# A change to a kernel

A Trainium2 kernel in raw Bass for eight cores. Each change is traced through the code before it is run; then its result is given, and at the end why.

## The inputs

From the reference program:

~~~python
kernel_name = 'mk_seq_postln_d1_jaxref_4096_a33fb0'
def setup_inputs(seed: int = 0):
    np.random.seed(seed)
    _w = jnp.asarray
    def _L0_attn_setup():
        import jax, jax.numpy as jnp
        import numpy as np
        BH = 32
        BW = 32
        key = jax.random.key(seed)
        k1, k2, k3, k4 = jax.random.split(key, 4)
        B, S, K, N = (2, 2048, 4096, 4096)
        data = jax.random.normal(k1, (B, S, K), dtype=jnp.float32)
        weight = jax.random.normal(k2, (N, K), dtype=jnp.float32) * 0.02
        bias = jax.random.normal(k3, (N,), dtype=jnp.float32) * 0.02
        Nb, Kb = (N // BH, K // BW)
        block_on = jax.random.uniform(k4, (Nb, Kb)) < 0.3
        mask = jnp.repeat(jnp.repeat(block_on, BH, axis=0), BW, axis=1).astype(jnp.int32)
        return {'data': data, 'mask': mask, 'weight': weight, 'bias': bias}
    _L0_attn_in = _L0_attn_setup()
    def _L0_ffn_setup():
        import jax, jax.numpy as jnp
        import numpy as np
        E = 8
        R = 16
        TOP_K = 2
        SCALING = 32.0 / 16.0
        D_IN = 4096
        D_OUT = 4096
        key = jax.random.key(seed)
        ks = jax.random.split(key, 6)
        x = jax.random.normal(ks[0], (4, 2048, D_IN), jnp.float32)
        Wb = jax.random.normal(ks[1], (D_OUT, D_IN), jnp.float32) * 0.02
        bias = jax.random.normal(ks[2], (D_OUT,), jnp.float32) * 0.02
        Wr = jax.random.normal(ks[3], (E, D_IN), jnp.float32) * 0.01
        A = jax.random.normal(ks[4], (E, R, D_IN), jnp.float32) * (1.0 / np.sqrt(D_IN))
        Bm = jax.random.normal(ks[5], (E, D_OUT, R), jnp.float32) * 0.01
        return {'x': x, 'Wb': Wb, 'bias': bias, 'Wr': Wr, 'A': A, 'Bm': Bm}
    _L0_ffn_in = _L0_ffn_setup()
    _d = {
        "L0_attn_data": _L0_attn_in["data"],
        "L0_attn_mask": _L0_attn_in["mask"],
        "L0_attn_weight": _L0_attn_in["weight"],
        "L0_attn_bias": _L0_attn_in["bias"],
        "L0_ffn_Wb": _L0_ffn_in["Wb"],
        "L0_ffn_bias": _L0_ffn_in["bias"],
        "L0_ffn_Wr": _L0_ffn_in["Wr"],
        "L0_ffn_A": _L0_ffn_in["A"],
        "L0_ffn_Bm": _L0_ffn_in["Bm"],
    }
    _x0 = _d["L0_attn_data"]
    _d["L0_attn_data"] = jax.random.normal(jax.random.fold_in(jax.random.key(seed), 1), (4, 4096, 4096), dtype=_x0.dtype)
    del _x0
    return _d
~~~

## The kernel

This version passes the check below. Parts that the changes do not touch are left out, as marked.

~~~python
import contextlib
import numpy as np
import ml_dtypes
import concourse.bass as bass
import concourse.mybir as mybir
from concourse.bass_utils import run_bass_kernel_spmd
F32 = mybir.dt.float32
BF16 = mybir.dt.bfloat16
I32 = mybir.dt.int32
AX = mybir.AxisListType.X
ALU = mybir.AluOpType
AF = mybir.ActivationFunctionType
BF = ml_dtypes.bfloat16
D = 4096
KT = D // 128
T = 2048
TW = 512
NTC = T // TW
E = 8
R = 16
ER = E * R
EPS = 1e-5
NCORES = 8
NW = 4
WT = KT + 1
NB = 4
NST = 4
NXR = 4
NSQ = 2
NO = 4
GRP = 4
DIR = 4
def make_units():
    u = [(0, n, tc) for tc in range(4) for n in range(GRP)]
    u += [(0, n, tc) for n in range(GRP, KT - GRP) for tc in range(4)]
    u += [(0, n, tc) for tc in (0, 1) for n in range(KT - GRP, KT)]
    u += [(0, n, tc) for n in range(KT - GRP, KT) for tc in (2, 3)]
    u += [(1, n, tc) for tc in (0, 1) for n in range(GRP)]
    u += [(1, n, tc) for n in range(GRP, KT) for tc in (0, 1)]
    u += [(2, n, tc) for n in range(KT - DIR) for tc in (2, 3)]
    return u
UNITS = make_units()
NO_OF = {u: i + 1 for i, u in enumerate(UNITS)}
L1_UNITS = 128
STATS_AT = (117, 126, 137, 148, 195, 212)
STATS_KT = {126: 8, 212: 28}
SUM_AT = {4 * n - 4: n for n in range(GRP, KT - GRP)}
SUM_AT.update({107: KT - 4, 109: KT - 3, 111: KT - 2, 113: KT - 1})
CLEAR_AT = {4 * n - 2: n for n in range(GRP + 1, KT - GRP)}
CLEAR_AT[12] = GRP
CLEAR_AT.update({108: KT - 4, 110: KT - 3, 112: KT - 2, 114: KT - 1})
LOW_RANK_AT = {165: 2, 172: 3}
NORM_AT = {}
# ... lines 54 to 59 left out
    NORM_AT.setdefault((126, 126, 126, 127, 127, 128, 128)[_p], []
                       ).append((1, _p))
for _p in range(11, 16):
    NORM_AT.setdefault((129, 129, 129, 130, 130)[_p - 11], []).append((1, _p))
POOL_SUMS = [i for i in range(117, 137) if i not in (129, 133)]
L2A_END = 192
NUNITS = len(UNITS)
BLOCKS = 8
GROUPS = 8 * BLOCKS
TURNS = 7
NPS = 8
P2 = 2 * (KT - DIR)
def tile_no(ph, n):
    return ph * KT + n
FIFTH = GRP
EXTRA = 3 * KT - DIR - 1
QT = 4
QW = KT // QT
SLOT, PREV, LOADS = {}, {}, {}
for _i in range(3 * KT):
    if _i in (FIFTH, EXTRA):
        SLOT[_i] = NW + (_i == FIFTH)
    elif _i >= 3 * KT - DIR:
        SLOT[_i] = _i - (3 * KT - DIR)
    else:
        SLOT[_i] = (_i - (_i > FIFTH)) % NW
    _same = [_j for _j in range(_i) if SLOT[_j] == SLOT[_i]]
    PREV[_i] = _same[-1] if _same else None
    LOADS[_i] = len([_j for _j in _same if _j > FIFTH]) + 1
def masked(n, part=QT - 1):
    return QT * n + part + 1 if n <= FIFTH else QT * (FIFTH + 1) + n - FIFTH
LAST_OF_TILE = {}
for _i, (_ph, _n, _tc) in enumerate(UNITS):
    LAST_OF_TILE[tile_no(_ph, _n)] = _i + 1
def build_program():
    nc = bass.Bass("TRN2", target_bir_lowering=False,
                   dynamic_dma_scratch_size=8192)
    def dram_in(name, shape, dt=F32):
        return nc.dram_tensor(name, shape, dt, kind="ExternalInput").ap()
    xk = dram_in("xk", [NTC, 8, 128, 4 * TW])
    mask = dram_in("mask", [KT, 128, 4096], I32)
    w0 = dram_in("w0", [KT, 128, KT * 128])
# ... lines 102 to 107 left out
    out = nc.dram_tensor("out", [2, KT, 128, TW], F32,
                         kind="ExternalOutput").ap()
    outt = nc.dram_tensor("outt", [BLOCKS, 128, D], F32, kind="ExternalOutput").ap()
    rdr = nc.dram_tensor("rdr", [NTC, KT, 128, TW], BF16, kind="Internal").ap()
    udr = nc.dram_tensor("udr", [2, KT, 128, TW], BF16, kind="Internal").ap()
# ... lines 113 to 119 left out
    with contextlib.ExitStack() as st:
        sem = lambda name: st.enter_context(nc.semaphore(name))
        sbuf = lambda name, shape, dt: st.enter_context(
            nc.sbuf_tensor(name, shape, dt))
        psum = lambda name: st.enter_context(
            nc.psum_tensor(name, [128, 512], F32))
        X = sbuf("X", [128, NTC * KT * TW], BF16)
        wall = sbuf("wt", [128, NW * WT * 128], BF16)
        wt = [wall[:, i * WT * 128:(i + 1) * WT * 128] for i in range(NW)]
        wtok = wall[:, :].rearrange("p (i c) -> p i c", c=WT * 128)
        ovA = sbuf("ovA", [128, 4096], BF16)
        ovB = sbuf("ovB", [128, 4096], BF16)
        mstg = [ovA[:, i * 2048:(i + 1) * 2048] for i in range(2)]
        at = ovA[:, :]
        ostg = [ovA[:, i * 1024:(i + 1) * 1024].bitcast(F32) for i in range(NO)]
        xres = [ovB[:, i * TW:(i + 1) * TW] for i in range(NXR)]
        g_t = ovB[:, 0:2048]
        wx = ovB[:, 2048:2560]
        wnx = ovB[:, 2560:3072]
        lorax = ovB[:, 3072:3200]
        tail = X[:, BLOCKS * (KT - DIR) * 128:2 * KT * TW]
        pstg = [tail[:, i * TW:(i + 1) * TW] for i in range(NPS)]
        stg = [sbuf(f"stg{i}", [128, TW], BF16) for i in range(NST)]
        S1 = sbuf("S1", [128, T], F32)
        S2 = sbuf("S2", [128, T], F32)
        sq = [sbuf(f"sq{i}", [128, TW], F32) for i in range(NSQ)]
        ln = sbuf("ln", [128, 4 * TW], F32)
        tmp = ln[:, 0:2 * TW]
        rstd = ln[:, 2 * TW:3 * TW]
        nmr = ln[:, 3 * TW:4 * TW]
        wfifth = ln[:, :].bitcast(BF16)
        lgT = sbuf("lgT", [128, TW], F32)
        ident = sbuf("ident", [128, 128], BF16)
        onesf = sbuf("onesf", [128, 128], F32)
        sel = sbuf("sel", [128, E], F32)
        bat = sbuf("bat", [128, KT], F32)
# ... lines 156 to 165 left out
        wv = sbuf("wv", [128, 4 * E], F32)
        smr = sbuf("smr", [128, 4], F32)
        rsr = sbuf("rsr", [128, 4], F32)
        wn = sbuf("wn", [128, 4 * E], BF16)
        mt = sbuf("mt", [128, 8], F32)
        vt = sbuf("vt", [128, 8], F32)
        rt = sbuf("rt", [128, 8], F32)
        nmt = sbuf("nmt", [128, 8], F32)
        ex = sbuf("ex", [128, 8], F32)
        rs = sbuf("rs", [128, 8], F32)
        rq = sbuf("rq", [128, 8], F32)
        tsum = sbuf("tsum", [128, 16], F32)
        biasl = tmp[:, 0:TW]
        yb = [tmp[:, TW:2 * TW], lgT[:, :]]
        pm = [psum(f"pm{i}") for i in range(NB)]
        ph_ = psum("ph")
        plog = psum("plog")
        pstA = psum("pstA")
        pstB = psum("pstB")
        HEAD = NTC * GRP
        side = [ph_, plog, pstA, pstB]
        def bank_of(i):
            if i < HEAD and (i // GRP) % 2:
                return side[i % NB]
            return pm[i % NB]
        def bank_user(i):
            return max(0, i - 7) if i < HEAD + NB else i - NB + 1
        def xt(tc, kt):
            o = (tc * KT + kt) * TW
            return X[:, o:o + TW]
        def wblk(i, kt):
            if i == EXTRA:
                return lorax if kt == KT else ovA[:, kt * 128:(kt + 1) * 128]
            if i == FIFTH:
                return wfifth[:, kt * 128:(kt + 1) * 128]
            return wt[SLOT[i]][:, kt * 128:(kt + 1) * 128]
        NOT_ = 12
        sums4 = [S[:, j * TW:(j + 1) * TW] for S in (S1, S2) for j in (0, 1)]
        def fstage(g):
            r = g % NOT_
            if r < 4:
                return tail[:, 2 * r * TW:2 * (r + 1) * TW].bitcast(F32)
            if r < 8:
                return ostg[r - 4]
            return sums4[r - 8]
        def xpiece(tc, p):
            o = (tc * KT + 4 * p) * TW
            return X[:, o:o + 4 * TW]
# ... lines 214 to 230 left out
        s_evict = sem("s_evict")
        s_s1 = sem("s_s1")
        s_sq = sem("s_sq")
        s_s2 = sem("s_s2")
        s_st = sem("s_st")
        s_msq = sem("s_msq")
        s_var = sem("s_var")
# ... lines 238 to 246 left out
        s_wn = sem("s_wn")
        s_wexp = sem("s_wexp")
        s_wx = sem("s_wx")
        s_g = sem("s_g")
        s_fin = sem("s_fin")
        s_tp = [sem(f"s_tp{i}") for i in range(NPS)]
        s_fa = sem("s_fa")
        s_fv = sem("s_fv")
        s_nmt = sem("s_nmt")
        s_ot = [sem(f"s_ot{i}") for i in range(NOT_)]
        s_bl = sem("s_bl")
        s_bq = sem("s_bq")
        s_ts = sem("s_ts")
        s_v = sem("s_v")
        block = st.enter_context(nc.Block())
        WB = (KT - DIR) * 128
        def ytok(b, n, tiles):
            o = b * WB + n * 128
            return X[:, o:o + tiles * 128]
        def p2_slot(i):
            k = i - (NUNITS - P2)
            return pstg[k % NPS]
        def acc(b):
            return pm[b % 2]
        @block.gpsimd
        def _(g):
            def load_mask(n):
                for h in range(2):
                    k = 2 * n + h
                    if k >= 2:
                        g.wait_ge(s_mred, k - 1)
                    g.dma_start(mstg[h], mask[n, :, h * 2048:(h + 1) * 2048]
                                ).then_inc(s_mask[h], 16)
            def load_w(ph, n):
                i = tile_no(ph, n)
                if i == EXTRA:
# ... lines 283 to 286 left out
                    g.dma_start(lorax, wb[n, :, KT * 128:WT * 128]
                                ).then_inc(s_w[NW], 16)
                    return
                if PREV[i] is not None:
                    g.wait_ge(s_unit, LAST_OF_TILE[PREV[i]])
                if ph == 0:
                    g.dma_start(wt[SLOT[i]][:, 0:KT * 128], w0[n, :, :]
                                ).then_inc(s_w[SLOT[i]], 16)
                else:
                    g.dma_start(wt[SLOT[i]][:, :], wb[n, :, :]
                                ).then_inc(s_w[SLOT[i]], 16)
            def load_parts(n):
                dst = wfifth if n == FIFTH else wt[SLOT[n]]
                for k in range(QT):
                    c = slice(k * QW * 128, (k + 1) * QW * 128)
                    g.dma_start(dst[:, c], w0[n, :, c]).then_inc(s_wq[n][k], 16)
            def load_x(tc, p):
                g.dma_start(xpiece(tc, p), xk[tc, p, :, :]
                            ).then_inc(s_x[tc][p], 16)
# ... lines 306 to 330 left out
            g.dma_start(wrt[:, 0:KT * E], wr).then_inc(s_wr, 16)
            def sums(no):
                ph, n, tc = UNITS[no - 1]
                sl = slice(tc * TW, (tc + 1) * TW)
                g.wait_ge(s_evict, no)
                g.wait_ge(s_s1, no - 1)
                g.tensor_tensor(S1[:, sl], S1[:, sl],
                                stg[(no - 1) % NST][:, :], ALU.add
                                ).then_inc(s_s1, 1)
                g.wait_ge(s_sq, no)
                g.wait_ge(s_s2, no - 1)
                g.tensor_tensor(S2[:, sl], S2[:, sl],
                                sq[(no - 1) % NSQ][:, :], ALU.add
                                ).then_inc(s_s2, 1)
            done = 0
            for no in POOL_SUMS:
# ... lines 347 to 350 left out
            for i in range(done, 2 * KT - DIR):
                load_w(1 + i // KT, i % KT)
            g.wait_ge(s_x1, NTC * 16)
            g.dma_start(biasl, bl).then_inc(s_bl, 16)
            for i in sorted(range(3 * KT - DIR, 3 * KT), key=PREV.get):
                load_w(2, i - 2 * KT)
        @block.sync
        def _(sy):
# ... lines 359 to 361 left out
            sy.dma_start(ident[:, :], identc).then_inc(s_const[2], 16)
            sy.dma_start(onesf[:, :], onesc).then_inc(s_const[3], 16)
            sy.dma_start(sel[:, :], selc).then_inc(s_const[4], 16)
            def reload(tc):
                sy.wait_ge(s_evict, NO_OF[(0, KT - 1, tc)])
                for p in range(8):
                    for kt in range(4 * p, 4 * p + 4):
                        i = NO_OF[(0, kt, tc)] - 1
                        sy.wait_ge(s_spill[i % NST], 16 * (i // NST + 1))
                    sy.dma_start(
                        xpiece(tc, p).rearrange("p (k t) -> p k t", t=TW),
                        rdr[tc, 4 * p:4 * p + 4, :, :].transpose([1, 0, 2])
                    ).then_inc(s_r[tc % 2][p], 16)
# ... lines 375 to 393 left out
            def fetch(k):
                i = NO_OF[(1, k % KT, k // KT)] - 1
                sy.wait_ge(s_spill[i % NST], 16 * (i // NST + 1))
                if k >= NST:
                    sy.wait_ge(s_fin, k - NST + 1)
                else:
                    sy.wait_ge(s_spill[k % NST], 16 * (L2A_END // NST))
                    sy.wait_ge(s_s1, L2A_END)
                    sy.wait_ge(s_sq, L2A_END)
                sy.dma_start(stg[k % NST][:, :], udr[k // KT, k % KT, :, :]
                             ).then_inc(s_urel[k % NST], 16)
            def store(j):
                sy.wait_ge(s_fin, j + 1)
                sy.dma_start(out[j // KT, j % KT, :, :], ostg[j % NO]
                             ).then_inc(s_out[j % NO], 16)
# ... lines 409 to 411 left out
            for i in range(NUNITS - P2, NUNITS):
                _ph, n, tc = UNITS[i]
                sy.wait_ge(s_evict, i + 1)
                for j in range(4):
                    sy.dma_start_transpose(
                        ytok(4 * (tc - 2) + j, n, 1),
                        p2_slot(i)[:, j * 128:(j + 1) * 128]
                    ).then_inc(s_tp[(i - (NUNITS - P2)) % NPS], 16)
                if 196 <= i + 1 <= 211 or 213 <= i + 1 <= 228:
                    for j in (fin, fin + 1):
# ... lines 422 to 432 left out
            for r in range(NOT_):
                sy.wait_ge(s_ot[r], 16 * len(range(r, GROUPS, NOT_)))
        @block.tensor
        def _(t):
            def stats(k, tc):
                last = NO_OF[(0 if k < 4 else 1 if tc < 2 else 2, KT - 1, tc)]
                t.wait_ge(s_s1, last)
                t.wait_ge(s_s2, last)
                if k == 0:
                    t.wait_ge(s_const[3], 16)
# ... lines 443 to 448 left out
                t.matmul(pstB[:, :], onesf[:, :], S2[:, tc * TW:(tc + 1) * TW],
                         start=True, stop=True).then_inc(s_st, 1)
            def low_rank(tc):
                if tc == 0:
                    t.wait_ge(s_at, 16)
                    t.wait_ge(s_wr, 16)
                else:
                    t.wait_ge(s_g, tc)
                for kt in range(KT):
                    if kt % 2 == 0:
                        t.wait_ge(s_x1, tc * 16 + kt // 2 + 1)
                    mm = t.matmul(ph_[:, :], at[:, kt * ER:(kt + 1) * ER],
                                  xt(tc, kt), start=(kt == 0),
                                  stop=(kt == KT - 1))
                mm.then_inc(s_h, 1)
                for kt in range(KT):
                    j = kt % 4
                    mm = t.matmul(plog[32 * j:32 * j + 32, :],
                                  wrt[:, kt * E:kt * E + 32], xt(tc, kt),
                                  start=(kt < 4), stop=(kt >= KT - 4))
                mm.then_inc(s_lg, 1)
            def by_token(tc):
                if tc == 0:
                    t.wait_ge(s_const[4], 16)
                t.wait_ge(s_lgc, tc + 1)
                for b in range(4):
                    mm = t.matmul(plog[:, b * E:(b + 1) * E],
                                  lgT[:, b * 128:(b + 1) * 128], sel[:, :],
                                  start=True, stop=True)
                mm.then_inc(s_tok, 1)
            def expand(tc):
                if tc == 0:
                    t.wait_ge(s_const[2], 16)
                t.wait_ge(s_wn, tc + 1)
                for b in range(4):
                    mm = t.matmul(plog[:, b * 128:(b + 1) * 128],
                                  wnx[:, b * ER:(b + 1) * ER], ident[:, :],
                                  start=True, stop=True)
                mm.then_inc(s_wexp, 1)
            def lora(i):
                ph, n, tc = UNITS[i]
                t.matmul(pm[i % NB][:, :], wblk(tile_no(ph, n), KT),
                         g_t[:, tc * TW:(tc + 1) * TW],
                         start=False, stop=True).then_inc(s_unit, 1)
            def token_sums():
                t.wait_ge(s_s1, NUNITS)
                t.wait_ge(s_s2, NUNITS)
                for b in range(BLOCKS):
                    o = 2 * TW + b * 128
                    t.matmul(plog[:, b:b + 1], S1[:, o:o + 128], onesf[:, 0:1],
                             start=True, stop=True)
                    mm = t.matmul(plog[:, 8 + b:9 + b], S2[:, o:o + 128],
                                  onesf[:, 0:1], start=True, stop=True)
                mm.then_inc(s_st, 1)
            for tc in range(NTC):
                steps = [((0, 1, 2, 3), range(8))]
                if tc == 0:
                    steps = [((0, 1), range(3)), ((2,), range(3)),
                             ((3,), range(3)), ((0, 1, 2, 3), range(3, 8))]
                for tiles, pieces in steps:
                    for p in pieces:
                        if 0 in tiles:
                            t.wait_ge(s_x[tc][p], 16)
                        for n in tiles:
                            i = tc * GRP + n
                            if tc == 0:
                                t.wait_ge(s_wm, masked(n, 4 * p // QW))
                            if p == 0 and bank_user(i):
                                t.wait_ge(s_evict, bank_user(i))
                            for kt in range(4 * p, 4 * p + 4):
                                mm = t.matmul(
                                    bank_of(i)[:, :],
                                    wt[n][:, kt * 128:(kt + 1) * 128],
                                    xt(tc, kt), start=(kt == 0),
                                    stop=(kt == KT - 1))
                            if p == 7:
                                mm.then_inc(s_unit, 1)
            routed = None
            for i, (ph, n, tc) in enumerate(UNITS):
                if i < HEAD:
                    continue
                if ph == 1 and n == 0:
                    low_rank(tc)
                    routed = (tc, i)
# ... lines 533 to 543 left out
                for kt in range(KT):
# ... lines 545 to 549 left out
                    if routed and i == routed[1] and kt == 16:
                        by_token(routed[0])
                    if routed and i == routed[1] + 1 and kt == 8:
                        expand(routed[0])
                    if i + 1 in STATS_AT and kt == STATS_KT.get(i + 1, 16):
                        k = STATS_AT.index(i + 1)
                        stats(k, k % 4)
                if ph == 0:
                    mm.then_inc(s_unit, 1)
                elif ph == 1 and n == 0:
                    pass
                elif ph == 1 and n == 1 and routed[1] == i - 1:
                    t.wait_ge(s_g, tc + 1)
                    lora(i - 1)
                    lora(i)
                else:
                    if (ph, n) == (2, 0):
                        t.wait_ge(s_g, tc + 1)
                    lora(i)
            for j in range(3 * KT - DIR, 3 * KT):
                t.wait_ge(s_w[SLOT[j]], 16 * LOADS[j])
            for b in range(BLOCKS):
                tc, o = 2 + b // 4, (b % 4) * 128
                t.wait_ge(s_evict, NUNITS - NB + 1 + b if b < 2
                          else NUNITS + b - 1)
                for kt in range(KT):
                    t.matmul(acc(b)[:, :], xt(tc, kt)[:, o:o + 128],
                             wtok[:, :, kt * 128:(kt + 1) * 128],
                             start=(kt == 0), stop=False)
                    if b == 0 and kt == 16:
                        token_sums()
                for j in range(DIR):
                    t.matmul(acc(b)[:, j * 128:(j + 1) * 128],
                             xt(tc, KT - DIR + j)[:, o:o + 128], ident[:, :],
                             start=False, stop=False)
                t.matmul(acc(b)[:, :], g_t[:, tc * TW + o:tc * TW + o + 128],
                         wtok[:, :, KT * 128:WT * 128],
                         start=False, stop=True).then_inc(s_unit, 1)
        @block.vector
        def _(v):
            vn = [0]
            def step(inst):
                inst.then_inc(s_v, 1)
                vn[0] += 1
                v.wait_ge(s_v, vn[0])
            def sum_mask(n):
                for h in range(2):
                    v.wait_ge(s_mask[h], 16 * (n + 1))
                    v.tensor_reduce(
                        bs[:, 2 * h:2 * h + 2].unsqueeze(2),
                        mstg[h].rearrange("p (b e) -> p b e", e=1024),
                        AX, ALU.add).then_inc(s_mred, 1)
                v.wait_ge(s_mred, 2 * n + 2)
                step(v.tensor_scalar(q[n % 2][:, :], bs[:, :], 0.0, None,
                                     ALU.is_gt))
            def clear_weights(n):
                tile = wfifth if n == FIFTH else wt[SLOT[n]]
                parts = QT if n <= FIFTH else 1
                for k in range(parts):
                    if n <= FIFTH:
                        v.wait_ge(s_wq[n][k], 16)
                    else:
                        v.wait_ge(s_w[SLOT[n]], 16 * LOADS[n])
                    size = KT * 128 // parts
                    w = tile[:, k * size:(k + 1) * size].rearrange(
                        "p (k m) -> p k m", m=128)
                    for b in range(4):
                        wsl = w[:, :, b * 32:(b + 1) * 32]
                        mm = v.tensor_scalar(wsl, wsl, q[n % 2][:, b:b + 1],
                                             None, ALU.mult)
                        if b < 3:
                            mm.then_inc(s_v, 1)
                            vn[0] += 1
                        else:
                            v.wait_ge(s_v, vn[0])
                            mm.then_inc(s_wm, 1)
            def evict(i):
                ph, n, tc = UNITS[i]
                bank = bank_of(i)[:, :]
                sqr = sq[i % NSQ][:, :]
                v.wait_ge(s_unit, i + 1)
                if ph == 2:
                    k = i - (NUNITS - P2)
                    dst = p2_slot(i)
                    if k >= NPS:
                        v.wait_ge(s_sq, i - NPS + 1)
                        v.wait_ge(s_tp[k % NPS], 64 * (k // NPS))
                else:
                    dst = stg[i % NST][:, :]
                    if i >= NST:
                        v.wait_ge(s_s1, i - NST + 1)
                        v.wait_ge(s_sq, i - NST + 1)
                        v.wait_ge(s_spill[i % NST], 16 * (i // NST))
                if ph == 0:
                    v.wait_ge(s_xres[i % NXR], 64 * (i // NXR + 1))
                    v.scalar_tensor_tensor(
                        dst, bank, bat[:, n:n + 1], xres[i % NXR],
                        ALU.add, ALU.add).then_inc(s_evict, 1)
                else:
                    v.scalar_tensor_tensor(
                        dst, bank, bft[:, n:n + 1], xt(tc, n),
                        ALU.add, ALU.add).then_inc(s_evict, 1)
                sl = slice(tc * TW, (tc + 1) * TW)
                if i + 1 in POOL_SUMS:
                    return
                v.wait_ge(s_evict, i + 1)
                v.wait_ge(s_s1, i)
                if n == 0:
                    v.tensor_copy(S1[:, sl], dst).then_inc(s_s1, 1)
                else:
                    v.tensor_tensor(S1[:, sl], S1[:, sl], dst,
                                    ALU.add).then_inc(s_s1, 1)
                v.wait_ge(s_sq, i + 1)
                v.wait_ge(s_s2, i)
                if n == 0:
                    v.tensor_copy(S2[:, sl], sqr).then_inc(s_s2, 1)
                else:
                    v.tensor_tensor(S2[:, sl], S2[:, sl], sqr,
                                    ALU.add).then_inc(s_s2, 1)
            def moments(k):
                v.wait_ge(s_msq, k + 1)
                step(v.scalar_tensor_tensor(rstd[:, :], pstB[:, :], 1.0 / D,
                                            nmr[:, :], ALU.mult,
                                            ALU.subtract))
                v.tensor_scalar(rstd[:, :], rstd[:, :], 0.0, EPS,
                                ALU.max, ALU.add).then_inc(s_var, 1)
                v.wait_ge(s_rstd, k + 1)
                step(v.scalar_tensor_tensor(pstA[:, :], pstA[:, :], 1.0 / D,
                                            rstd[:, :], ALU.mult, ALU.mult))
            def normalise(tc, p):
                if p % 2 == 0:
# ... lines 681 to 692 left out
            def copy_logits(tc):
                v.wait_ge(s_lg, tc + 1)
                if tc:
                    v.wait_ge(s_tok, tc)
                v.tensor_copy(lgT[:, :], plog[:, :]).then_inc(s_lgc, 1)
            def route(tc):
                v.wait_ge(s_tok, tc + 1)
# ... lines 700 to 715 left out
                v.wait_ge(s_exp, tc + 1)
                step(v.tensor_tensor(wv[:, :], exr[:, :], msk[:, :], ALU.mult))
                step(v.reduce_sum(smr[:, :].unsqueeze(2), wv3, axis=AX))
                step(v.reciprocal(rsr[:, :], smr[:, :]))
                step(v.scalar_tensor_tensor(
                    wn[:, :].rearrange("p (b e) -> p b e", e=E), wv3, 2.0,
                    wide(rsr), ALU.mult, ALU.mult))
                if tc:
                    v.wait_ge(s_wexp, tc)
# ... lines 725 to 728 left out
            def weigh(tc):
                v.wait_ge(s_wx, tc + 1)
                v.wait_ge(s_h, tc + 1)
                v.tensor_tensor(g_t[:, tc * TW:(tc + 1) * TW], ph_[:, :], wx,
                                ALU.mult).then_inc(s_g, 1)
            def final(j):
                v.wait_ge(s_urel[j % NST], 16 * (j // NST + 1))
                src = stg[j % NST][:, :]
                dst = ostg[j % NO]
                if j == 0:
                    v.wait_ge(s_h, 4)
                if j >= NO:
                    v.wait_ge(s_out[j % NO], 16 * (j // NO))
                step(v.tensor_tensor(dst, src, pstB[:, :], ALU.mult))
                v.tensor_tensor(dst, dst, pstA[:, :],
                                ALU.subtract).then_inc(s_fin, 1)
            def block_evict(b):
                no = NUNITS + 1 + b
                v.wait_ge(s_unit, no)
                if b == 0:
                    v.wait_ge(s_bl, 16)
                v.scalar_tensor_tensor(yb[b % 2], acc(b)[:, :], 1.0, biasl,
                                       ALU.mult, ALU.add,
                                       accum_out=rs[:, b:b + 1]
                                       ).then_inc(s_evict, 1)
                v.wait_ge(s_evict, no)
            def block_moments(b):
                c = slice(b, b + 1)
                step(v.tensor_scalar(nmt[:, c], rs[:, c], -1.0 / D, tsum[:, c],
                                     ALU.mult, ALU.add))
                step(v.scalar_tensor_tensor(ex[:, c], nmt[:, c], nmt[:, c],
                                            tsum[:, 8 + b:9 + b], ALU.mult,
                                            ALU.subtract))
                v.wait_ge(s_bq, b + 1)
                v.tensor_scalar(vt[:, c], rq[:, c], ex[:, c], EPS,
                                ALU.subtract, ALU.max).then_inc(s_var, 1)
            def finish(g):
                b = g // 8
                v.wait_ge(s_rstd, 7 + b)
                if g >= NOT_:
                    v.wait_ge(s_ot[g % NOT_], 16 * (g // NOT_))
                src = ytok(b, 4 * (g % 8), 4) if g % 8 < TURNS else yb[b % 2]
                v.tensor_scalar(fstage(g), src, nmt[:, b:b + 1],
                                rt[:, b:b + 1], ALU.add, ALU.mult
                                ).then_inc(s_fv, 1)
            v.memset(wrt[:, KT * E:KT * E + 24], 0.0).then_inc(s_zero, 1)
            fin = 0
            for i, (ph, n, tc) in enumerate(UNITS):
                no = i + 1
                if i == 0:
                    for j in range(GRP):
# ... lines 780 to 782 left out
                    v.wait_ge(s_const[1], 16)
                if ph == 1 and n == 0 and tc == 0:
                    normalise(1, 7)
                    copy_logits(0)
# ... lines 787 to 790 left out
                    normalise(1, 10)
                if ph == 1 and n == 0 and tc == 1:
                    copy_logits(1)
                    route(1)
                    weigh(1)
                if i in LOW_RANK_AT:
                    copy_logits(LOW_RANK_AT[i])
                    route(LOW_RANK_AT[i])
                    weigh(LOW_RANK_AT[i])
                if no in STATS_AT:
                    moments(STATS_AT.index(no))
                evict(i)
                if no in SUM_AT:
                    sum_mask(SUM_AT[no])
                if no in CLEAR_AT:
                    clear_weights(CLEAR_AT[no])
                for q_ in NORM_AT.get(no, ()):
                    normalise(*q_)
                if 196 <= no <= 211 or 213 <= no <= 228:
                    final(fin)
                    final(fin + 1)
                    fin += 2
            v.wait_ge(s_st, 7)
            v.tensor_scalar(tsum[:, 0:8], plog[:, 0:8], -1.0 / D, None, ALU.mult
                            ).then_inc(s_ts, 1)
            v.tensor_scalar(tsum[:, 8:16], plog[:, 8:16], 1.0 / D, EPS,
                            ALU.mult, ALU.add).then_inc(s_ts, 1)
            v.wait_ge(s_ts, 2)
            for r in range(NPS):
                v.wait_ge(s_tp[r], 64 * len(range(r, P2, NPS)))
            for b in range(BLOCKS):
                block_evict(b)
                block_moments(b)
                for q_ in range(1, 8, 2):
                    finish(8 * b + q_)
        @block.scalar
        def _(sc):
            from concourse.hw_specs import get_activation_tables
            for idx, (nm, funcs) in enumerate(
                    get_activation_tables(nc.m.arch).items()):
                if nm == "natural_log_exp_and_others":
                    sc.add_instruction(mybir.InstLoadActFuncSet(
                        name=nc.get_next_instruction_name(),
                        act_func_set_id=idx, ins=[], outs=[]))
                    break
            def deviation(k):
                sc.wait_ge(s_st, k + 1)
                sc.activation(nmr[:, :], pstA[:, :], AF.Square, scale=1.0 / D
                              ).then_inc(s_msq, 1)
                sc.wait_ge(s_var, k + 1)
                sc.activation(nmr[:, :], rstd[:, :], AF.Ln).then_inc(s_ln, 1)
                sc.wait_ge(s_ln, k + 1)
                sc.activation(pstB[:, :], nmr[:, :], AF.Exp, scale=-0.5)
                sc.activation(rstd[:, :], nmr[:, :], AF.Exp, scale=-0.5
                              ).then_inc(s_rstd, 1)
            def block_deviation(b):
                c = slice(b, b + 1)
                sc.wait_ge(s_evict, NUNITS + 1 + b)
                if b == 0:
                    sc.wait_ge(s_s2, NUNITS)
                sc.activation(sq[0][:, :], yb[b % 2], AF.Square,
                              scale=D ** -0.5, accum_out=rq[:, c]
                              ).then_inc(s_bq, 1)
                sc.wait_ge(s_var, 7 + b)
                sc.activation(rt[:, c], vt[:, c], AF.Ln).then_inc(s_ln, 1)
                sc.wait_ge(s_ln, 7 + b)
                sc.activation(rt[:, c], rt[:, c], AF.Exp, scale=-0.5
                              ).then_inc(s_rstd, 1)
                sc.wait_ge(s_rstd, 7 + b)
                sc.activation(mt[:, c], nmt[:, c], AF.Identity,
                              scale=rt[:, c]).then_inc(s_nmt, 1)
            def finish(g):
                b = g // 8
                sc.wait_ge(s_nmt, b + 1)
                if g >= NOT_:
                    sc.wait_ge(s_ot[g % NOT_], 16 * (g // NOT_))
                sc.activation(fstage(g), ytok(b, 4 * (g % 8), 4), AF.Identity,
                              scale=rt[:, b:b + 1], bias=mt[:, b:b + 1]
                              ).then_inc(s_fa, 1)
            def exponentials(tc):
                sc.wait_ge(s_dlt, tc + 1)
                sc.activation(exr[:, :], dlt[:, :], AF.Exp).then_inc(s_exp, 1)
                sc.wait_ge(s_wexp, tc + 1)
                if tc:
                    sc.wait_ge(s_g, tc)
                sc.activation(wx, plog[:, :], AF.Copy).then_inc(s_wx, 1)
            for i, (ph, n, tc) in enumerate(UNITS):
                no = i + 1
                if ph == 1 and n == 0:
                    exponentials(tc)
                if i in LOW_RANK_AT:
                    exponentials(LOW_RANK_AT[i])
                if no in STATS_AT:
                    deviation(STATS_AT.index(no))
                src = p2_slot(i) if ph == 2 else stg[i % NST][:, :]
                sc.wait_ge(s_evict, no)
                if i >= NSQ:
                    sc.wait_ge(s_s2, i - NSQ + 1)
                sc.activation(sq[i % NSQ][:, :], src,
                              AF.Square).then_inc(s_sq, 1)
                if ph == 0:
                    sc.dma_start(rdr[tc, n, :, :], src
                                 ).then_inc(s_spill[i % NST], 16)
                if ph == 1:
                    sc.dma_start(udr[tc, n, :, :], src
                                 ).then_inc(s_spill[i % NST], 16)
            for r in range(NPS):
                sc.wait_ge(s_tp[r], 64 * len(range(r, P2, NPS)))
            for b in range(BLOCKS):
                block_deviation(b)
                for q_ in range(0, 8, 2):
                    finish(8 * b + q_)
    return nc
def kernel(L0_attn_data, L0_attn_mask, L0_attn_weight, L0_attn_bias,
           L0_ffn_Wb, L0_ffn_bias, L0_ffn_Wr, L0_ffn_A, L0_ffn_Bm):
    f32 = lambda a: np.asarray(a, dtype=np.float32)
    cont = np.ascontiguousarray
    x = f32(L0_attn_data).reshape(NCORES, NTC, TW, D)
    w0 = f32(L0_attn_weight).reshape(KT, 128, 128, 32).transpose(0, 2, 3, 1)
    mask = np.asarray(L0_attn_mask, dtype=np.int32).reshape(
        KT, 4, 32, 128, 32).transpose(0, 3, 1, 2, 4)
    wb = f32(L0_ffn_Wb).reshape(KT, 128, KT, 128).transpose(0, 3, 2, 1)
    bm = f32(L0_ffn_Bm).reshape(E, KT, 128, R).transpose(1, 0, 3, 2)
    wb = np.concatenate([wb, bm.reshape(KT, ER, 1, 128)], axis=2)
    common = {
        "mask": cont(mask.reshape(KT, 128, 4096)),
        "w0": cont(w0.reshape(KT, 128, KT * 128)),
        "wb": cont(wb.reshape(KT, 128, WT * 128)),
        "ba": cont(f32(L0_attn_bias).reshape(KT, 128).T),
        "bf": cont(f32(L0_ffn_bias).reshape(KT, 128).T),
        "bl": cont(np.broadcast_to(f32(L0_ffn_bias)[D - DIR * 128:],
                                   (128, DIR * 128))),
        "wr": cont(f32(L0_ffn_Wr).reshape(E, KT, 128).transpose(2, 1, 0)
                   .reshape(128, KT * E)),
        "am": cont(f32(L0_ffn_A).reshape(ER, KT, 128).transpose(2, 1, 0)
                   .reshape(128, KT * ER)),
    }
    in_maps = []
    for c in range(NCORES):
        m = dict(common)
        xc = x[c]
        m["xk"] = cont(xc.reshape(NTC, TW, 128, 8, 4).transpose(0, 3, 2, 4, 1)
                       .reshape(NTC, 8, 128, 4 * TW))
        in_maps.append(m)
    nc = build_program()
    res = run_bass_kernel_spmd(nc, in_maps, core_ids=list(range(NCORES)))
    shards = [np.concatenate(
        [np.asarray(r["out"]).transpose(0, 3, 1, 2).reshape(2 * TW, D),
         np.asarray(r["outt"]).reshape(2 * TW, D)], axis=0)
        for r in res.results]
    full = np.concatenate(shards, axis=0)
    return full.reshape(L0_attn_data.shape[0], L0_attn_data.shape[1], D)
~~~

## The check

Each version is built for the chip and then run in the instruction-level simulator with its race detector on. The run must end, and the outputs must be finite and agree with the reference within bounds. A version can fail by a data race, a semaphore race, a deadlock, NaN or inf, wrong values, a read of memory that it has not written, or a refusal by the build. The simulator fills memory that was never written with NaN and refuses most reads of bytes that still belong to an earlier tile.

## Change 1, to the kernel above

~~~diff
--- before.py
+++ after.py
@@ -69,6 +69,8 @@
 TURNS = 7
 NPS = 8
 P2 = 2 * (KT - DIR)
+PT = (KT - DIR) // 4
+PART_AT = {212 + 14 * _m + _b: (_m, _b) for _m in range(3) for _b in range(BLOCKS)}
 def tile_no(ph, n):
     return ph * KT + n
 FIFTH = GRP
@@ -138,6 +140,7 @@
         wnx = ovB[:, 2560:3072]
         lorax = ovB[:, 3072:3200]
         tail = X[:, BLOCKS * (KT - DIR) * 128:2 * KT * TW]
+        junk = ovB[:, 2048:2048 + PT * 128]
         pstg = [tail[:, i * TW:(i + 1) * TW] for i in range(NPS)]
         stg = [sbuf(f"stg{i}", [128, TW], BF16) for i in range(NST)]
         S1 = sbuf("S1", [128, T], F32)
@@ -175,6 +178,8 @@
         rs = sbuf("rs", [128, 8], F32)
         rq = sbuf("rq", [128, 8], F32)
         tsum = sbuf("tsum", [128, 16], F32)
+        pr = sbuf("pr", [128, 4 * BLOCKS], F32)
+        pq = sbuf("pq", [128, 4 * BLOCKS], F32)
         biasl = tmp[:, 0:TW]
         yb = [tmp[:, TW:2 * TW], lgT[:, :]]
         pm = [psum(f"pm{i}") for i in range(NB)]
@@ -256,13 +261,17 @@
         s_ot = [sem(f"s_ot{i}") for i in range(NOT_)]
         s_bl = sem("s_bl")
         s_bq = sem("s_bq")
-        s_ts = sem("s_ts")
+        s_bp = sem("s_bp")
         s_v = sem("s_v")
         block = st.enter_context(nc.Block())
         WB = (KT - DIR) * 128
         def ytok(b, n, tiles):
             o = b * WB + n * 128
             return X[:, o:o + tiles * 128]
+        def turned(m, b):
+            last = 2 * (PT * m + PT - 1) + b // 4
+            return [(r, len(range(r, last + 1, NPS)))
+                    for r in range(b // 4, NPS, 2)]
         def p2_slot(i):
             k = i - (NUNITS - P2)
             return pstg[k % NPS]
@@ -490,16 +499,6 @@
                 t.matmul(pm[i % NB][:, :], wblk(tile_no(ph, n), KT),
                          g_t[:, tc * TW:(tc + 1) * TW],
                          start=False, stop=True).then_inc(s_unit, 1)
-            def token_sums():
-                t.wait_ge(s_s1, NUNITS)
-                t.wait_ge(s_s2, NUNITS)
-                for b in range(BLOCKS):
-                    o = 2 * TW + b * 128
-                    t.matmul(plog[:, b:b + 1], S1[:, o:o + 128], onesf[:, 0:1],
-                             start=True, stop=True)
-                    mm = t.matmul(plog[:, 8 + b:9 + b], S2[:, o:o + 128],
-                                  onesf[:, 0:1], start=True, stop=True)
-                mm.then_inc(s_st, 1)
             for tc in range(NTC):
                 steps = [((0, 1, 2, 3), range(8))]
                 if tc == 0:
@@ -576,8 +575,6 @@
                     t.matmul(acc(b)[:, :], xt(tc, kt)[:, o:o + 128],
                              wtok[:, :, kt * 128:(kt + 1) * 128],
                              start=(kt == 0), stop=False)
-                    if b == 0 and kt == 16:
-                        token_sums()
                 for j in range(DIR):
                     t.matmul(acc(b)[:, j * 128:(j + 1) * 128],
                              xt(tc, KT - DIR + j)[:, o:o + 128], ident[:, :],
@@ -632,7 +629,6 @@
                     k = i - (NUNITS - P2)
                     dst = p2_slot(i)
                     if k >= NPS:
-                        v.wait_ge(s_sq, i - NPS + 1)
                         v.wait_ge(s_tp[k % NPS], 64 * (k // NPS))
                 else:
                     dst = stg[i % NST][:, :]
@@ -650,7 +646,7 @@
                         dst, bank, bft[:, n:n + 1], xt(tc, n),
                         ALU.add, ALU.add).then_inc(s_evict, 1)
                 sl = slice(tc * TW, (tc + 1) * TW)
-                if i + 1 in POOL_SUMS:
+                if ph == 2 or i + 1 in POOL_SUMS:
                     return
                 v.wait_ge(s_evict, i + 1)
                 v.wait_ge(s_s1, i)
@@ -742,6 +738,19 @@
                 step(v.tensor_tensor(dst, src, pstB[:, :], ALU.mult))
                 v.tensor_tensor(dst, dst, pstA[:, :],
                                 ALU.subtract).then_inc(s_fin, 1)
+            def part_sums(m, b):
+                for r, k in turned(m, b):
+                    v.wait_ge(s_tp[r], 64 * k)
+                step(v.reduce_sum(pr[:, 4 * b + m:4 * b + m + 1],
+                                  ytok(b, PT * m, PT), axis=AX))
+            def total(b):
+                c, d = slice(b, b + 1), slice(8 + b, 9 + b)
+                step(v.reduce_sum(tsum[:, c], pr[:, 4 * b:4 * b + 4], axis=AX))
+                step(v.tensor_scalar(tsum[:, c], tsum[:, c], -1.0 / D, None,
+                                     ALU.mult))
+                v.wait_ge(s_bp, 3 * BLOCKS + b + 1)
+                step(v.reduce_sum(tsum[:, d], pq[:, 4 * b:4 * b + 4], axis=AX))
+                step(v.tensor_scalar(tsum[:, d], tsum[:, d], EPS, None, ALU.add))
             def block_evict(b):
                 no = NUNITS + 1 + b
                 v.wait_ge(s_unit, no)
@@ -800,6 +809,8 @@
                 if no in STATS_AT:
                     moments(STATS_AT.index(no))
                 evict(i)
+                if no in PART_AT:
+                    part_sums(*PART_AT[no])
                 if no in SUM_AT:
                     sum_mask(SUM_AT[no])
                 if no in CLEAR_AT:
@@ -810,19 +821,16 @@
                     final(fin)
                     final(fin + 1)
                     fin += 2
-            v.wait_ge(s_st, 7)
-            v.tensor_scalar(tsum[:, 0:8], plog[:, 0:8], -1.0 / D, None, ALU.mult
-                            ).then_inc(s_ts, 1)
-            v.tensor_scalar(tsum[:, 8:16], plog[:, 8:16], 1.0 / D, EPS,
-                            ALU.mult, ALU.add).then_inc(s_ts, 1)
-            v.wait_ge(s_ts, 2)
-            for r in range(NPS):
-                v.wait_ge(s_tp[r], 64 * len(range(r, P2, NPS)))
+            for b in range(4):
+                part_sums(3, b)
             for b in range(BLOCKS):
+                total(b)
                 block_evict(b)
                 block_moments(b)
                 for q_ in range(1, 8, 2):
                     finish(8 * b + q_)
+                if b < 4:
+                    part_sums(3, b + 4)
         @block.scalar
         def _(sc):
             from concourse.hw_specs import get_activation_tables
@@ -843,11 +851,24 @@
                 sc.activation(pstB[:, :], nmr[:, :], AF.Exp, scale=-0.5)
                 sc.activation(rstd[:, :], nmr[:, :], AF.Exp, scale=-0.5
                               ).then_inc(s_rstd, 1)
+            bp = [0]
+            def part_squares(m, b):
+                if bp[0]:
+                    sc.wait_ge(s_bp, bp[0])
+                bp[0] += 1
+                for r, k in turned(m, b):
+                    sc.wait_ge(s_tp[r], 64 * k)
+                if (m, b) == (0, 0):
+                    sc.wait_ge(s_g, NTC)
+                sc.activation(junk, ytok(b, PT * m, PT), AF.Square,
+                              scale=D ** -0.5,
+                              accum_out=pq[:, 4 * b + m:4 * b + m + 1]
+                              ).then_inc(s_bp, 1)
             def block_deviation(b):
                 c = slice(b, b + 1)
                 sc.wait_ge(s_evict, NUNITS + 1 + b)
                 if b == 0:
-                    sc.wait_ge(s_s2, NUNITS)
+                    sc.wait_ge(s_s2, L2A_END)
                 sc.activation(sq[0][:, :], yb[b % 2], AF.Square,
                               scale=D ** -0.5, accum_out=rq[:, c]
                               ).then_inc(s_bq, 1)
@@ -882,7 +903,11 @@
                     exponentials(LOW_RANK_AT[i])
                 if no in STATS_AT:
                     deviation(STATS_AT.index(no))
-                src = p2_slot(i) if ph == 2 else stg[i % NST][:, :]
+                if no in PART_AT:
+                    part_squares(*PART_AT[no])
+                if ph == 2:
+                    continue
+                src = stg[i % NST][:, :]
                 sc.wait_ge(s_evict, no)
                 if i >= NSQ:
                     sc.wait_ge(s_s2, i - NSQ + 1)
@@ -894,12 +919,14 @@
                 if ph == 1:
                     sc.dma_start(udr[tc, n, :, :], src
                                  ).then_inc(s_spill[i % NST], 16)
-            for r in range(NPS):
-                sc.wait_ge(s_tp[r], 64 * len(range(r, P2, NPS)))
+            for b in range(4):
+                part_squares(3, b)
             for b in range(BLOCKS):
                 block_deviation(b)
                 for q_ in range(0, 8, 2):
                     finish(8 * b + q_)
+                if b < 4:
+                    part_squares(3, b + 4)
     return nc
 def kernel(L0_attn_data, L0_attn_mask, L0_attn_weight, L0_attn_bias,
            L0_ffn_Wb, L0_ffn_bias, L0_ffn_Wr, L0_ffn_A, L0_ffn_Bm):
~~~

### Trace

1. The diff, hunk by hunk.
 - Constants: `PT` and `PART_AT` are added.
 - `junk` is a new view of ovB from column 2048. `pr` and `pq` are new [128, 32] fp32 buffers.
 - `s_ts` becomes `s_bp`. `turned(m, b)` lists slots and counts of `s_tp`.
 - `token_sums` goes, with its two waits, its matmuls into plog and its seventh `s_st` increment.
 - `evict` in ph 2 loses the `s_sq` wait and no longer adds to S1 or S2.
 - Vector gains `part_sums` and `total`, and loses the `s_st` 7 wait, the `s_ts` steps and the wait on all eight `s_tp`.
 - Scalar gains `part_squares`, skips its ph 2 squares, waits `s_s2` for `L2A_END`, and loses its wait on all eight `s_tp`.

2. Numbers. KT = 32, DIR = 4, so P2 = 56 and PT = 7. Units: 112 + 16 = 128 in ph 0, 64 in ph 1 (ending at 192), 56 in ph 2, so NUNITS = 248. Ph 2 unit k has no = 193 + k; even k is tc 2 and odd k is tc 3; its slot is k % 8. PART_AT covers 212..219, 226..233 and 240..247, with no key twice.

3. Do any waits now ask for counts that never come? `s_s1`, `s_s2` and `s_sq` stop at 192. Stats 4 and 5 wait for NO_OF[(1, 31, 0)] = 191 and NO_OF[(1, 31, 1)] = 192. `fetch` waits for L2A_END = 192, as does `block_deviation` now. The other printed waits above 192 were those in `token_sums`, in ph 2 `evict` and in the scalar loop, and all are gone. `s_st` ends at 6 and no printed line waits for 7. `s_var`, `s_ln` and `s_rstd` reach 6 from the stats, and blocks add one each, so 7 + b still matches.

4. Can the part waits deadlock against sync? For m = 0, b = 0, `last` = 12, whose unit is no 205, awaited by vector at 212. For m = 0, b = 4, `last` = 13, no 206. For m = 1, the last are 26 and 27 (219, 220), awaited from 226. For m = 2, 40 and 41 (233, 234), awaited from 240. Sync reaches each of those after stores whose `final` calls vector has already made in earlier trips. For m = 3 the last are 54 and 55, awaited after the loop. The printed waits make no cycle; the sync lines left out cannot be checked.

5. Are the counts right? `turned(0, 0)` gives slots 0, 2, 4, 6 with len(range(r, 13, 8)) = 2, 2, 2, 1. Tc 2 units up to k = 12 are 0, 2, 4, 6, 8, 10, 12: slots 0, 2 and 4 twice, slot 6 once. `turned(0, 4)` gives slots 1, 3, 5, 7 with 2, 2, 2, 1, also right. The next batch on a slot is issued only after `evict` has waited for the previous 64s, so a wait has one meaning and all four 16s of each unit are in. The DMA page of the Trainium skill has the full increment mean landed data, so the reads of `ytok` are safe.

6. Is `junk` free? It spans ovB columns 2048 to 2944, over wx (2048..2560) and part of wnx (2560..3072), below lorax at 3072 and above g_t. wx is last read by `weigh(3)`, which increments `s_g` to 4. PE's read of wnx precedes `s_wexp` 4, which precedes that wx write. `sc.wait_ge(s_g, NTC)` closes it at (0, 0), and each later write of junk waits for `s_bp`.

7. Are the sums complete and scaled? Columns 4b..4b+3 of pr and pq are each written once, over 28 tiles. The square is scaled by D ** -0.5, so it carries 1/D; `total` multiplies the sum by -1/D and adds EPS. These match the old formulas. `total(b)` waits for `s_bp` 25 + b. Scalar's order is 24 parts, then (3, 0..3) giving 25..28, then (3, 4) as 29 after block 0, so `total(4)` waits for 29, correct. Vector's own pr reads follow `step` waits.

8. S1 and S2 as output staging: `sums4` is tc 0 and 1 of both. PE last reads these in stats 5, before `s_st` 6. Scalar waits for it in `deviation(5)` and vector through `s_msq` 6 in `moments(5)`. The loss of the wait for 7 does no harm there.

9. Ph 2 eviction without `s_sq`: the scalar read of `pstg` no longer exists, so the only remaining reader is the transpose, covered for reuse by `v.wait_ge(s_tp[k % NPS], 64 * (k // NPS))`.

10. What did the removed loops over all eight `s_tp` protect? Besides the `ytok` reads, they protected the output stages in `tail`. `fstage(g)` for g % 12 < 4 is `tail[:, 2 * r * TW:2 * (r + 1) * TW]`, that is, pstg slots 2r and 2r + 1. Block 0 writes: scalar g = 0 writes slots 0 and 1, vector g = 1 writes 2 and 3, scalar g = 2 writes 4 and 5, vector g = 3 writes 6 and 7.

11. Who has waited for the last readers of the odd slots by then? The last batches there are k = 49, 51, 53, 55, and complete at `s_tp` = 64 * 7 = 448. `evict` of those units waits only for 384. `turned(2, b)` with b ≥ 4 has `last` = 41 and count 6 on slot 1 and 5 on slots 3, 5 and 7. The new loop before the blocks runs `part_sums(3, b)` and `part_squares(3, b)` for b in 0..3, whose slots are `range(0, 8, 2)`: 0, 2, 4, 6 only. The first wait for 448 on slots 1, 3, 5, 7 is in part (3, 4), which comes after block 0's finishes on both engines.

12. Could another path order it? Scalar's `finish(0)` follows `s_nmt` 1, then `s_evict` 249, then PE's block 0. PE waits there for `s_evict` and `s_w`; neither says that a transpose of those last batches has read its source. `s_evict` 248 merely permits sync to issue the transposes of k = 55. The `s_ot` waits begin at g = 12. Sync's stores wait for the finishes, not the reverse. Sharing queues gives no completion order by the DMA page. Thus the scalar write to slot 1 and the transposes of k = 49 reading slot 1 are unordered, and likewise vector on slot 3 with k = 51. In time the block 0 matmuls may hide it, but nothing in the printed code enforces that.

13. Weighing. The counts, the sums, `junk` and the staging in S1 hold. The unordered write over odd pstg slots in block 0 does not depend on schedule for its lack of order, so a race detector should report it, the first being scalar `finish(0)` over slot 1 against a transpose read. Wrong values would come only if timing made the overwrite real. The forecast is a data race.

Verdict before the run: it fails with a data race (chance of passing: 5 in 100).

### Result

The version failed with a data race.

~~~text
RaceCondition: Single-core race (core 0)
WRITE(X) without proper synchronization with prior op READ(X) that updates s_tp7 to 400, but this WRITE only waited on s_tp7 >= 384. The prior op is SDMA packets on HWDGE queue of SP (qSPDynamicHW) engines 0,1,2,3,4,5,6,7,8,9,10,11,12,13,14,15 (#897 on engine 0).
Prior Instruction I-1968 :  SP DmaTransposeAnt out=[dt.bfloat16@X_set+17792:[[65536, 128], [1, 128]]] in=[dt.bfloat16@X_set+32256:[[65536, 128], [1, 128]]] tile_src_rows=16 tile_src_cols=128  update:S[s_tp7]+=16
Current Instruction I-15177 : DVE TensorScalarPtr out=[dt.float32@X_set+15872:[[32768, 128], [1, 512]]] in=[dt.bfloat16@X_set+1536:[[65536, 128], [1, 512]], dt.float32@nmt_set:[[8, 128], [1, 1]], dt.float32@rt_set:[[8, 128], [1, 1]]] op0=AluOpType.add reverse0=False op1=AluOpType.mult reverse1=False apply_transpose=False is_tensor_scalar_addr=False is_scalar_tensor_tensor=False is_tensor_tensor_scan=False negate_second_output=False  update:S[s_fv]++1
~~~

## Trying a fix

Step 11 found this fault. In the message, the transpose reads X from 32256 (slot 7, k = 55) on s_tp7; the write at fp32 15872 is vector's g = 3 over slots 6 and 7. Both engines need every s_tp at 448 before block 0.

~~~diff
--- before.py
+++ after.py
@@ -824,4 +824,6 @@
             for b in range(4):
                 part_sums(3, b)
+            for r in range(NPS):
+                v.wait_ge(s_tp[r], 64 * len(range(r, P2, NPS)))
             for b in range(BLOCKS):
                 total(b)
@@ -922,4 +924,6 @@
             for b in range(4):
                 part_squares(3, b)
+            for r in range(NPS):
+                sc.wait_ge(s_tp[r], 64 * len(range(r, P2, NPS)))
             for b in range(BLOCKS):
                 block_deviation(b)
~~~

Each engine now waits for all seven batches of every slot before its first write into tail, so all pstg reads are over. The 448 counts are the final totals. Sync reaches the last transposes through evictions and finals that vector has already issued, so no cycle arises in the printed lines. The remaining risk is a fault in later blocks, or a left-out wait, that the first error hid; the part counts and junk appear ordered. Chance of passing: 90 in 100.

The patched version passed the check.

The pass confirms the cause and ends the race; the patched version was not run on a chip. It cures the fault. "Both engines need every s_tp at 448 before block 0" asks too much: in block 0 vector stages over slots 2, 3, 6, 7 and scalar over 0, 1, 4, 5. Both engines had already waited for 448 on `s_tp[6]` in their parts (3, 0..3), that is, for k = 54. The transposes of k = 49, 51 and 53 were issued before it on the same queue of SP, and on each DMA engine their reads come before the later writes and increments of k = 54. Only k = 55 is issued after k = 54, so of the added waits only vector's on `s_tp[7]` supplies the order that was missing. Scalar never stages over slot 7, so its added loop is not needed for this fault. "first write into tail" means the first `fstage` write, since `evict` writes there earlier.

## Why change 1 failed

The message asks for an order between vector's write and the read by the transposes of k = 55. By the DMA page of the Trainium skill the full count of their semaphore gives it. The completion of a later DMA on the same queues would also show that earlier reads are over, but no transpose follows k = 55, and vector had waited only for 384 on `s_tp7`. Before the change, both engines passed a loop over all `NPS` slots before block 0, which protected the `fstage` writes over `tail` as well as the `ytok` reads.

A chip lacks this order too. Block 0's matmuls and the activations come between, so the transposes have likely finished in practice; whether data would be spoiled was not run.

The trace in hindsight. The forecast of a data race was right, and the loss of the loop over all slots is its cause. Steps 10 and 11 decided it.

Step 12 is false where it calls scalar's write to slot 1 unordered with k = 49, and vector's write to slot 3 unordered with k = 51. It took the lack of an order between DMA writes for a lack of any order: the full count of k = 54, on which both engines had waited, shows that those earlier reads are over.

Step 13 is false in "the first being scalar `finish(0)` over slot 1", and too wide in "odd pstg slots": only slot 7 was open. The reported pair is vector's g = 3 against k = 55, a unit in step 11's list of last batches.

The recounted values 205, 206, 219, 220, 233, 234, 384, 448 and 25 + b hold. Step 4 set aside left-out sync lines. The pass of the patched version settles, for this checker, the doubts on deadlock, `junk`, the partial sums and the staging in S1 and S2.

To carry over. When a wait on all slots of a ring is replaced by waits for just the data a step reads, list every later write that reuses the ring's memory, and check that each such write is ordered after the last DMA read of every slot it overwrites, for example by that DMA's own full count or by that of a later DMA on the same queues of the same DMA engines.
